# A change to a kernel

A Trainium2 kernel in raw Bass. Each change is traced through the code before it is run; then its result is given, and at the end why.

## The inputs

From the reference program:

~~~python
kernel_name = 'mk_pixart_seq_d4_seqx_r8_1f26ae'
~~~

The reference program's inputs, by name, type and shape:

~~~text
x: float32 [4, 256, 128]
cond_1024: float32 [4, 128]
ctx_1024: float32 [4, 1601, 128]
L0_xcond_ln_gamma: float32 [128]
L0_xcond_ln_beta: float32 [128]
L0_xcond_Wq: float32 [128, 128]
L0_xcond_Wk: float32 [128, 128]
L0_xcond_Wv: float32 [128, 128]
L0_xcond_router_W: float32 [384, 3]
L0_xcond_router_b: float32 [3]
L0_xcond_e_w1: float32 [3, 384, 256]
L0_xcond_e_b1: float32 [3, 256]
L0_xcond_e_w2: float32 [3, 256, 128]
L0_xcond_e_b2: float32 [3, 128]
L0_xcond_gate_w1: float32 [384, 128]
L0_xcond_gate_b1: float32 [128]
L0_xcond_gate_w2: float32 [128, 128]
L0_xcond_gate_b2: float32 [128]
L0_xcond_out_w: float32 [128, 128]
L0_xcond_out_b: float32 [128]
L1_xcond_ln1_g: float32 [128]
L1_xcond_ln1_b: float32 [128]
L1_xcond_aff1_w: float32 [128, 256]
L1_xcond_aff1_b: float32 [256]
L1_xcond_ln2_g: float32 [128]
L1_xcond_ln2_b: float32 [128]
L1_xcond_aff2_w: float32 [128, 256]
L1_xcond_aff2_b: float32 [256]
L1_xcond_sa_qw: float32 [128, 128]
L1_xcond_sa_qb: float32 [128]
L1_xcond_sa_kw: float32 [128, 128]
L1_xcond_sa_kb: float32 [128]
L1_xcond_sa_vw: float32 [128, 128]
L1_xcond_sa_vb: float32 [128]
L1_xcond_sa_ow: float32 [128, 128]
L1_xcond_sa_ob: float32 [128]
L1_xcond_ca_qw: float32 [128, 128]
L1_xcond_ca_qb: float32 [128]
L1_xcond_ca_kw: float32 [128, 128]
L1_xcond_ca_kb: float32 [128]
L1_xcond_ca_vw: float32 [128, 128]
L1_xcond_ca_vb: float32 [128]
L1_xcond_ca_ow: float32 [128, 128]
L1_xcond_ca_ob: float32 [128]
L1_xcond_ffn_w1: float32 [128, 512]
L1_xcond_ffn_b1: float32 [512]
L1_xcond_ffn_w2: float32 [512, 128]
L1_xcond_ffn_b2: float32 [128]
L2_xcond_ln1_w: float32 [256, 128]
L2_xcond_ln1_b: float32 [256]
L2_xcond_ln2_w: float32 [256, 128]
L2_xcond_ln2_b: float32 [256]
L2_xcond_ln3_w: float32 [256, 128]
L2_xcond_ln3_b: float32 [256]
L2_xcond_qkv_w: float32 [384, 128]
L2_xcond_sa_out_w: float32 [128, 128]
L2_xcond_q_w: float32 [128, 128]
L2_xcond_k_w: float32 [128, 128]
L2_xcond_v_w: float32 [128, 128]
L2_xcond_ca_out_w: float32 [128, 128]
L2_xcond_ffn_w1: float32 [512, 128]
L2_xcond_ffn_b1: float32 [512]
L2_xcond_ffn_w2: float32 [128, 512]
L2_xcond_ffn_b2: float32 [128]
L3_xcond_w_ada: float32 [128, 1152]
L3_xcond_b_ada: float32 [1152]
L3_xcond_w_qkv: float32 [128, 384]
L3_xcond_b_qkv: float32 [384]
L3_xcond_w_so: float32 [128, 128]
L3_xcond_b_so: float32 [128]
L3_xcond_w_q: float32 [128, 128]
L3_xcond_b_q: float32 [128]
L3_xcond_w_kv: float32 [128, 256]
L3_xcond_b_kv: float32 [256]
L3_xcond_w_co: float32 [128, 128]
L3_xcond_b_co: float32 [128]
L3_xcond_w_m1: float32 [128, 1024]
L3_xcond_b_m1: float32 [1024]
L3_xcond_w_m2: float32 [512, 128]
L3_xcond_b_m2: float32 [128]
~~~

## The kernel

This version passes the check below. Parts that the changes do not touch are left out, as marked.

~~~python
import numpy as np
import concourse.bass as bass
from concourse import mybir
F32 = mybir.dt.float32
BF16 = mybir.dt.bfloat16
ALU = mybir.AluOpType
ACT = mybir.ActivationFunctionType
AX = mybir.AxisListType
P = 128
D = 128
HEADS, HD = 16, 8
GROUP = 4
GROUPS = HEADS // GROUP
BATCHES, TOK, CTX = 4, 256, 1601
PAIR = 2
N = PAIR * TOK
CTX_TILES = -(-CTX // P)
SHIFT, WIN = 32, 64
TOPK = 16
# ... lines 20 to 24 left out
SCALE = float(np.float32(1.0) / np.sqrt(np.float32(HD)))
LOW = -3.0e38
BY_DIM = np.array([(h, d) for d in range(HD) for h in range(HEADS)])
BY_GROUP = np.array([(GROUP * g + j, d) for g in range(GROUPS) for d in range(HD) for j in range(GROUP)])
# ... lines 29 to 65 left out
class SemaphoreSet:
    def __init__(self, nc, name, n):
        self.sems = [nc.alloc_semaphore(f"{name}{i}") for i in range(n)]
        self.range = range(self.sems[0].num, self.sems[0].num + n)
        self.used = 0
    def take(self, n=1):
        got = self.sems[self.used:self.used + n]
        self.used += n
        return got[0] if n == 1 else got
def build_program(nc, x_in, ctx_in, cond_in, weights_in, modw_in, bias_in, const_in, rope_in, out, last_stage=99):
# ... lines 76 to 80 left out
    ident = sb("ident", [P, P])
# ... lines 82 to 88 left out
    tmp_a = sb("tmp_a", [P, N])
# ... lines 90 to 96 left out
    k_room = sb("k_room", [P, 3 * GROUP * CTX], BF16)
    values = sb("values", [P, PAIR * CTX_TILES, VROW])
    attn_tok = sb("attn_tok", [P, PAIR, 2, D])
    attn = sb("attn", [P, N])
    heads_out = sb("heads_out", [P, TOK])
# ... lines 102 to 104 left out
    neg_parts = sb("neg_parts", [P, 2, 2, 3, GROUP], BF16)
    neg_rows = [sb(f"neg_rows{i}", [24, P], BF16) for i in range(2)]
    sums_inv = sb("sums_inv", [P, 2, GROUP])
    shared = sb("shared", [P, 9920])
    slots = [k_room[:, i * GROUP * CTX:(i + 1) * GROUP * CTX] for i in range(3)]
    slots.append(shared[:, 9920 - GROUP * CTX // 2:9920].bitcast(BF16))
    k_stack = [v.rearrange("p (j n) -> p j n", j=GROUP) for v in slots]
    k_tokens = k_room[:, 0:HEADS * N].rearrange("p (h n) -> p h n", h=HEADS)
    def part(first, shape):
        size = int(np.prod(shape))
        v = shared[:, first:first + size]
# ... lines 116 to 127 left out
    probs = [part(1024 * i, [GROUP, TOK]) for i in range(4)]
# ... lines 129 to 131 left out
    v0 = part(PAIR * CTX, [PAIR * CTX_TILES, D])
    probs0 = [part(PAIR * CTX + PAIR * CTX_TILES * D + TOK * i, [TOK]) for i in range(3)]
    neg_row0 = shared[0:1, 7424:7424 + N]
    untaken = [part(CTX * i, [CTX]) for i in range(2)]
    weight_e = [part(CTX * (2 + i), [CTX]) for i in range(2)]
    probs_t = [part(4 * CTX + CTX_TILES * P * i, [CTX_TILES, P]) for i in range(2)]
    best = sb("best", [P, 2, TOPK + 1])
    ps = nc.alloc_psum_tensor("ps", [P, 8, 512], F32)
# ... lines 140 to 142 left out
    def bias(name, i=0):
# ... lines 144 to 155 left out
    def tile_rows(t):
        return min(P, CTX - t * P)
    def load_constants():
        s, other = semaphores()
        loaded, cond_loaded, filled, silu_done, mod_ready, biased, step = [s.take() for _ in range(7)]
        with nc.Block() as block:
            @block.sync
            def _(sp):
# ... lines 164 to 167 left out
                sp.dma_start(ident[:, :], const_in[:, 0:P]).then_inc(loaded, 16)
# ... lines 169 to 182 left out
            def _(dve):
# ... lines 184 to 186 left out
                dve.tensor_copy(ident16[:, :], ident[:, :])
# ... lines 188 to 211 left out
    def load_pair(pair):
        s, other = semaphores()
        loaded, copied, made = s.take(), s.take(), s.take()
        with nc.Block() as block:
# ... lines 216 to 223 left out
            def _(dve):
# ... lines 225 to 228 left out
                for i, name in enumerate(("1aff1", "1aff2")):
                    for b in range(PAIR):
                        dve.tensor_scalar(lnw[:, i, b, 0:1], modc(name, b, 0), bias(f"1g{i + 1}"), None, ALU.mult)
                        dve.scalar_tensor_tensor(lnw[:, i, b, 1:2], modc(name, b, 0), bias(f"1b{i + 1}"),
# ... lines 233 to 255 left out
    def layer_norm(eps, affine):
# ... lines 257 to 259 left out
        with nc.Block() as block:
# ... lines 261 to 269 left out
            def _(act):
                act.wait_ge(centred, 1)
                act.activation(tmp_b[:, :], tmp_a[:, :], ACT.Square).then_inc(squared, 1)
                act.wait_ge(var_ready, 1)
                act.wait_ge(mean_ready, 1)
                act.activation(tmp_b[:, :], var, ACT.Sqrt, bias=eps_col[eps]).then_inc(root_done, 1)
            @block.vector
            def _(dve):
                dve.wait_ge(mean_ready, 1)
                dve.tensor_tensor(tmp_a[:, :], x[:, :], mean, ALU.subtract).then_inc(centred, 1)
# ... lines 280 to 283 left out
                dve.tensor_tensor(tmp_a[:, :], tmp_a[:, :], tmp_b[:, :], ALU.mult).then_inc(scaled, 1)
                dve.wait_ge(scaled, 1)
                for b in range(PAIR):
                    scale, shift = affine(b)
                    dve.tensor_scalar(normed[:, b * TOK:(b + 1) * TOK], tmp_a[:, b * TOK:(b + 1) * TOK],
                                      scale, shift, ALU.mult, ALU.add).then_inc(done, 1)
    def dense(jobs):
        s, other = semaphores()
        product_ready, emptied = s.take(), s.take()
        with nc.Block() as block:
# ... lines 294 to 297 left out
            def _(pe):
                for i, (terms, dst, func, b) in enumerate(jobs):
                    if i >= 4:
                        pe.wait_ge(emptied, i - 3)
                    for k, (lhs, rhs) in enumerate(terms):
# ... lines 303 to 305 left out
            def _(act):
                for i, (terms, dst, func, b) in enumerate(jobs):
                    act.wait_ge(product_ready, i + 1)
                    act.activation(dst, ps[:, i % 4, 0:dst.shape[1]], func, bias=b).then_inc(emptied, 1)
    def add_to_x(terms, b_col, gate=None):
        s, other = semaphores()
        product_ready, gated, added = s.take(), s.take(), s.take()
        with nc.Block() as block:
# ... lines 314 to 317 left out
            def _(pe):
                for k, (lhs, rhs) in enumerate(terms):
# ... lines 320 to 322 left out
            def _(dve):
# ... lines 324 to 331 left out
                for b in range(PAIR):
                    cols = slice(b * TOK, (b + 1) * TOK)
                    dve.tensor_scalar(tmp_a[:, cols], ps[:, 0, cols], b_col, gate(b), ALU.add, ALU.mult) \
                        .then_inc(gated, 1)
                dve.wait_ge(gated, PAIR)
                dve.tensor_tensor(x[:, :], tmp_a[:, :], x[:, :], ALU.add).then_inc(added, 1)
    def project_heads(split_jobs, value_jobs, w_v, rope=False, load_rope=False, fourth_slot=False):
        s, other = semaphores()
        (proj_ready, exact_done, hi_done, rest_done, mid_done, lo_done, turned, rotated, v_ready, v_done,
         rope_loaded, filled) = [s.take() for _ in range(12)]
        with nc.Block() as block:
# ... lines 343 to 354 left out
            def _(pe):
                v_next = 0
                def value_group(i):
                    if i >= 2:
                        pe.wait_ge(v_done, i - 1)
                    for k, (src, tile) in enumerate(value_jobs[i]):
                        mm = pe.matmul(ps[0:src.shape[1], 4 + i % 2, k * D:(k + 1) * D], src, w_v, start=True, stop=True)
                    mm.then_inc(v_ready, 1)
                for c, (src, wk, wr, b, cos, sin, dst) in enumerate(split_jobs):
# ... lines 364 to 380 left out
            def _(act):
                v_next = 0
                def value_group(i):
                    act.wait_ge(v_ready, i + 1)
                    jobs = value_jobs[i]
                    rows, tile = jobs[0][0].shape[1], jobs[0][1]
                    dst = values[0:rows, tile:tile + len(jobs), 0:HEADS * VH] \
                        .rearrange("p t (h c) -> p t h c", c=VH)[:, :, :, 0:HD]
                    src = ps[0:rows, 4 + i % 2, 0:len(jobs) * D].rearrange("p (t h d) -> p t h d", t=len(jobs), d=HD)
                    for k in range(len(jobs)):
                        mm = act.copy(dst[:, k], src[:, k])
                    mm.then_inc(v_done, 1)
                for c, (src, wk, wr, b, cos, sin, dst) in enumerate(split_jobs):
                    n = src.shape[1]
                    if rope:
                        act.wait_ge(rotated, c + 1)
                        act.copy(dst[:, 0, :], split_f[:, c % 2, 0:n]).then_inc(hi_done, 1)
                    else:
                        act.wait_ge(proj_ready, c + 1)
                        if c >= 2:
                            act.wait_ge(rest_done, c - 1)
                        act.activation(split_f[:, c % 2, 0:n], ps[:, c % 2, 0:n], ACT.Identity, bias=b) \
                            .then_inc(exact_done, 1)
                        act.activation(dst[:, 0, :], ps[:, c % 2, 0:n], ACT.Identity, bias=b).then_inc(exact_done, 1)
# ... lines 405 to 411 left out
            def _(dve):
                if load_rope:
                    dve.wait_ge(rope_loaded, 16)
                for c, (src, wk, wr, b, cos, sin, dst) in enumerate(split_jobs):
# ... lines 416 to 426 left out
                    dve.tensor_tensor(rest, exact, dst[:, 0, :], ALU.subtract).then_inc(rest_done, 1)
                    dve.wait_ge(rest_done, c + 1)
# ... lines 429 to 442 left out
    def load_keys(sp, u, ring, terms, copies):
        b, g, slot = u // GROUPS, u % GROUPS, u % ring
        for i in range(3):
            sp.dma_start(k_stack[slot][8 * i:8 * i + 8, :, :],
                         k_parts[32 * g:32 * g + 32, i, b * CTX:(b + 1) * CTX]).then_inc(terms[slot], 16)
        sp.wait_ge(terms[slot], 48 * (u // ring + 1))
        for j in (1, 2):
            sp.dma_start(k_stack[slot][24 * j:24 * j + 24, :, :], k_stack[slot][0:24, :, :]) \
                .then_inc(copies[slot], 16)
    HALF = (CTX + 1) // 2
    def attention(kind, v_bias):
        s, other = semaphores()
        cross = kind == "cross"
        tiles = CTX_TILES if cross else 2
        units = PAIR * GROUPS
        steps = units * tiles
# ... lines 459 to 461 left out
        (st_ready, exp_done, pv_done, a_ready, max_done, small, neg_ready, neg_turned, rows_ready,
         o_copied, o_turned, normalised, all_turned, inverted, cleared) = [s.take() for _ in range(15)]
        chunks = {"cross": 16, "self": 2, "window": 1}[kind]
        smalls = 4 if cross else 3
        keys_of = tile_rows if cross else (lambda t: P)
        a_at = [round(chunks * t / tiles) for t in range(tiles + 1)]
        def key(rows, u, j, at, n):
            b, g = u // GROUPS, u % GROUPS
            if cross:
                return k_stack[u % 4][0:rows, j, at:at + n]
            return k_tokens[0:rows, 4 * g + j, b * TOK + at:b * TOK + at + n]
        def query(rows, u, j, at, n):
            b, g = u // GROUPS, u % GROUPS
            return q_stack[0:rows, 4 * g + j, b * TOK + at:b * TOK + at + n]
        with nc.Block() as block:
            @block.sync
            def _(sp):
                sp.sem_clear(other)
                def rows_out(u):
                    b, g = u // GROUPS, u % GROUPS
                    sp.wait_ge(rows_ready, u + 1)
                    for qt in range(2):
                        sp.dma_start(q_stack[96:99, 4 * g:4 * g + 4, b * TOK + qt * P:b * TOK + (qt + 1) * P],
                                     neg_rows[u % 2][12 * qt:12 * qt + 12, :]).then_inc(neg_loaded[u % 2], 16)
                if cross:
# ... lines 487 to 491 left out
                    for u in range(1, units):
                        rows_out(u)
                        if u + 3 < units:
                            sp.wait_ge(st_ready, 2 * tiles * u)
                            load_keys(sp, u + 3, 4, k_terms, k_copies)
                else:
                    load_token_keys(sp, k_terms[0], q_loaded)
                    for u in range(units):
                        rows_out(u)
            @block.tensor
            def _(pe):
                def phase_a(u, c):
# ... lines 504 to 509 left out
                    if cross:
                        r, half = c // 2, c % 2
                        j, qt = r // 2, r % 2
                        for col in range(0, HALF - half, 512):
                            width = min(512, HALF - half - col)
                            mm = pe.matmul(ps[:, bank + col // 512, 0:width], query(SCORE_ROWS, u, j, qt * P, P),
                                           key(SCORE_ROWS, u, j, half * HALF + col, width), start=True, stop=True)
                    elif kind == "self":
                        for i in range(4):
                            j, qt = (4 * c + i) // 2, i % 2
                            mm = pe.matmul(ps[:, bank + i // 2, (i % 2) * TOK:(i % 2 + 1) * TOK],
                                           query(SCORE_ROWS, u, j, qt * P, P), key(SCORE_ROWS, u, j, 0, TOK),
                                           start=True, stop=True)
                    else:
                        for r in range(8):
                            j, qt = r // 2, r % 2
                            for h in range(2):
                                at = qt * P + h * WIN
# ... lines 528 to 538 left out
                def scores_t(n):
# ... lines 540 to 542 left out
                    rows = keys_of(t)
                    for hp in range(2):
                        if n >= 1:
                            pe.wait_ge(exp_done, 2 * n - 1 + hp)
                        for i in range(2):
# ... lines 548 to 554 left out
                            else:
                                mm = pe.matmul(ps[0:rows, 4 + hp, i * TOK:(i + 1) * TOK],
                                               key(MAX_ROWS, u, j, t * P, rows), query(MAX_ROWS, u, j, 0, TOK),
                                               start=True, stop=True)
                        mm.then_inc(st_ready, 1)
                def weighted(n):
                    u, t = n // tiles, n % tiles
                    b, g = u // GROUPS, u % GROUPS
                    rows = keys_of(t)
                    pe.wait_ge(exp_done, 2 * (n + 1))
                    if t == 0 and u >= 1:
                        pe.wait_ge(normalised, u)
                    for j in range(4):
                        lhs = values[0:rows, b * tiles + t, (4 * g + j) * VH:(4 * g + j) * VH + 32]
                        if kind == "window":
                            mm = pe.matmul(ps[32 * j:32 * j + 32, 6, t * P:(t + 1) * P], lhs,
                                           probs[n % 4][:, j, 0:P], start=True, stop=True)
                        else:
                            mm = pe.matmul(ps[32 * j:32 * j + 32, 6, 0:TOK], lhs, probs[n % 4][0:rows, j, :],
                                           start=(t == 0), stop=(t == tiles - 1))
                    mm.then_inc(pv_done, 1)
                def turn_heads(u):
                    pe.wait_ge(o_copied, u + 1)
                    for qt in range(2):
                        mm = pe.transpose(ps[:, 6, TOK + qt * P:TOK + (qt + 1) * P], heads_out[:, qt * P:(qt + 1) * P],
                                          ident[:, :])
                    mm.then_inc(o_turned, 1)
# ... lines 582 to 584 left out
                for u in range(2 if cross else units):
# ... lines 586 to 589 left out
                if not cross:
                    turn_maxima(units - 1)
                for n in range(steps + 2):
# ... lines 593 to 595 left out
                    if n > tiles and n % tiles == 2 % tiles:
                        turn_heads((n - 2) // tiles - 1)
                    if cross and n < steps:
                        if u + 2 < units:
                            for c in range(a_at[t], a_at[t + 1]):
                                phase_a(u + 2, c)
                        if t == 1 and u + 1 < units:
                            turn_maxima(u + 1)
                    if n >= 2:
                        weighted(n - 2)
                turn_heads(units - 1)
                pe.wait_ge(normalised, units)
                for i in range(2 * PAIR):
                    mm = pe.transpose(ps[:, 0, i * P:(i + 1) * P], attn_tok[:, i // 2, i % 2, :], ident[:, :])
                mm.then_inc(all_turned, 1)
            @block.vector
            def _(dve):
# ... lines 613 to 642 left out
                    dve.wait_ge(small, k + 1)
                    dve.scalar_tensor_tensor(rest, m, -1.0, parts[:, :, 0, :], ALU.mult, ALU.subtract) \
                        .then_inc(small, 1)
                    dve.wait_ge(small, k + 2)
                    dve.tensor_copy(parts[:, :, 1, :], rest).then_inc(small, 1)
                    dve.wait_ge(small, k + 3)
                    dve.tensor_tensor(parts[:, :, 2, :], rest, parts[:, :, 1, :], ALU.subtract).then_inc(neg_ready, 1)
                def heads_to_tokens(u):
                    b, g = u // GROUPS, u % GROUPS
                    dve.wait_ge(o_turned, u + 1)
                    got = ps[:, 6, TOK:2 * TOK].rearrange("p (t j c) -> p t j c", t=2, j=GROUP)
                    dve.reciprocal(sums_inv[:, :, :], got[:, :, :, HD]).then_inc(inverted, 1)
                    dve.wait_ge(inverted, u + 1)
                    dst = attn_tok[:, b, :, 32 * g:32 * g + 32].rearrange("p t (j d) -> p t j d", j=GROUP)
                    inv = sums_inv[:, :, :].unsqueeze(3).to_broadcast([P, 2, GROUP, HD])
                    dve.tensor_tensor(dst, got[:, :, :, 0:HD], inv, ALU.mult).then_inc(normalised, 1)
                if kind == "window":
                    for i in range(4):
                        dve.memset(probs[i][:, :, 0:P], 0.0).then_inc(cleared, 1)
                if cross:
                    maxima_of(0)
                    maxima_of(1)
                    for u in range(units):
                        if u + 2 < units:
                            maxima_of(u + 2, u - 1 if u >= 1 else None)
                        elif u >= 1:
                            heads_to_tokens(u - 1)
                    heads_to_tokens(units - 1)
                else:
                    for u in range(units):
                        maxima_of(u)
                    for u in range(units):
                        heads_to_tokens(u)
            @block.scalar
            def _(act):
                def rows_of_maxima(u):
                    act.wait_ge(neg_turned, u + 1)
                    if u >= 2:
                        act.wait_ge(neg_loaded[u % 2], 32 * (u // 2))
                    act.copy(neg_rows[u % 2][:, :], ps[0:24, 7, 0:P // 2].bitcast(BF16)).then_inc(rows_ready, 1)
                def copy_heads(u):
                    act.wait_ge(pv_done, (u + 1) * tiles)
                    if u >= 1:
                        act.wait_ge(o_turned, u)
                    act.copy(heads_out[:, :], ps[:, 6, 0:TOK]).then_inc(o_copied, 1)
                if kind == "window":
                    act.wait_ge(cleared, 4)
                for u in range(1 if cross else units):
                    rows_of_maxima(u)
                for n in range(steps):
                    u, t = n // tiles, n % tiles
                    rows = keys_of(t)
                    if n >= 4:
                        act.wait_ge(pv_done, n - 3)
                    for hp in range(2):
                        act.wait_ge(st_ready, 2 * n + hp + 1)
                        if kind == "window":
                            for h in range(2):
                                half = slice(h * WIN, (h + 1) * WIN)
                                src = ps[half, 4 + hp, 0:2 * WIN].rearrange("p (j q) -> p j q", j=2)
                                e = act.activation(probs[n % 4][half, 2 * hp:2 * hp + 2, half], src,
                                                   ACT.Exp, scale=SCALE)
                        else:
                            src = ps[0:rows, 4 + hp, :].rearrange("p (j q) -> p j q", j=2)
                            e = act.activation(probs[n % 4][0:rows, 2 * hp:2 * hp + 2, :], src,
                                               ACT.Exp, scale=SCALE)
                        e.then_inc(exp_done, 1)
                    if t == 1 and u >= 1:
                        copy_heads(u - 1)
                    if cross and t == 1 and u + 1 < units:
                        rows_of_maxima(u + 1)
                copy_heads(units - 1)
                act.wait_ge(all_turned, 1)
                b_ap = 0.0 if v_bias is None else v_bias
                act.activation(attn[:, :], ps[:, 0, :], ACT.Identity, bias=b_ap).then_inc(o_copied, 1)
    def top_attention(v_bias):
        s, other = semaphores()
        q_loaded = s.take()
        k_terms, k_copies = s.take(3), s.take(3)
        (s_ready, top8, taken8, top16, taken16, e_done, rest_done, weight_done, t_ready, t_copied,
# ... lines 723 to 730 stand in the diff
            def _(sp):
                sp.sem_clear(other)
                load_keys(sp, 0, 3, k_terms, k_copies)
                load_queries(sp, q_loaded)
                for u in range(1, units):
                    if u >= 3:
                        sp.wait_ge(s_ready, 8 * (u - 2))
                    load_keys(sp, u, 3, k_terms, k_copies)
            @block.tensor
            def _(pe):
                def score_tile(i):
                    u, r = i // 8, i % 8
                    b, g, slot, j, qt = u // GROUPS, u % GROUPS, u % 3, r // 2, r % 2
                    if r == 0:
                        pe.wait_ge(k_copies[slot], 32 * (u // 3 + 1))
                    if i >= 1:
                        pe.wait_ge(e_done, i)
                    for col in range(0, CTX, 512):
                        width = min(512, CTX - col)
                        mm = pe.matmul(ps[:, col // 512, 0:width],
                                       q_stack[0:SCORE_ROWS, 4 * g + j, b * TOK + qt * P:b * TOK + (qt + 1) * P],
                                       k_stack[slot][0:SCORE_ROWS, j, col:col + width], start=True, stop=True)
# ... lines 753 to 796 stand in the diff
                    mm = pe.transpose(ps[:, 7, i * P:(i + 1) * P], attn_tok[:, i // 2, i % 2, :], ident[:, :])
                mm.then_inc(all_turned, 1)
            @block.vector
            def _(dve):
# ... lines 801 to 807 stand in the diff
                    inv = sums_inv[:, :, :].unsqueeze(3).to_broadcast([P, 2, GROUP, HD])
                    dve.tensor_tensor(dst, got[:, :, :, 0:HD], inv, ALU.mult).then_inc(normalised, 1)
                for i in range(total):
                    top, left = best[:, i % 2, :], untaken[i % 2]
                    dve.wait_ge(s_ready, i + 1)
                    if i >= 2:
                        dve.wait_ge(e_done, i - 1)
                        dve.wait_ge(rest_done, i - 1)
                    dve.max(top[:, 0:8], scores).then_inc(top8, 1)
                    if i >= 2:
                        dve.wait_ge(weight_done, i - 1)
                    dve.wait_ge(top8, i + 1)
                    dve.tensor_scalar(top[:, TOPK:TOPK + 1], top[:, 0:1], -SCALE, None, ALU.mult)
                    dve.match_replace(left, top[:, 0:8], scores, LOW).then_inc(taken8, 1)
                    dve.wait_ge(taken8, i + 1)
# ... lines 823 to 860 stand in the diff
                            .then_inc(rest_done, 1)
                copy_heads(units - 1)
                act.wait_ge(all_turned, 1)
                act.activation(attn[:, :], ps[:, 7, :], ACT.Identity, bias=v_bias).then_inc(o_copied, 1)
            @block.gpsimd
            def _(pool):
                for i in range(total):
                    pool.wait_ge(rest_done, i + 1)
                    pool.wait_ge(e_done, i + 1)
                    pool.tensor_tensor(weight_e[i % 2], weight_e[i % 2], untaken[i % 2], ALU.subtract) \
                        .then_inc(weight_done, 1)
    def project_prototypes():
        jobs = [([(w("0q"), normed[:, :])], tmp_a[:, :])]
        flat = ctx[:, :, :].rearrange("p b n -> p (b n)")
        k_flat = k0.rearrange("p b n -> p (b n)")
        for c in range(0, PAIR * CTX, 512):
            n = min(512, PAIR * CTX - c)
            jobs.append(([(w("0k"), flat[:, c:c + n])], k_flat[:, c:c + n]))
        for b in range(PAIR):
            for t in range(CTX_TILES):
                rows = tile_rows(t)
                jobs.append(([(ctx[:, b, t * P:t * P + rows], w("0v"))], v0[0:rows, b * CTX_TILES + t, :]))
        s, other = semaphores()
        product_ready, act_emptied, dve_emptied = s.take(), s.take(), s.take()
        with nc.Block() as block:
            @block.sync
            def _(sp):
                sp.sem_clear(other)
            @block.tensor
            def _(pe):
                for i, (terms, dst) in enumerate(jobs):
                    if i >= 4:
                        pe.wait_ge(act_emptied if i % 2 == 0 else dve_emptied, (i - 4) // 2 + 1)
                    lhs, rhs = terms[0]
                    pe.matmul(ps[0:dst.shape[0], i % 4, 0:dst.shape[1]], lhs, rhs, start=True, stop=True) \
                        .then_inc(product_ready, 1)
            @block.scalar
            def _(act):
                for i, (terms, dst) in enumerate(jobs):
                    if i % 2 == 0:
                        act.wait_ge(product_ready, i + 1)
                        act.copy(dst, ps[0:dst.shape[0], i % 4, 0:dst.shape[1]]).then_inc(act_emptied, 1)
            @block.vector
            def _(dve):
                for i, (terms, dst) in enumerate(jobs):
                    if i % 2 == 1:
                        dve.wait_ge(product_ready, i + 1)
                        dve.tensor_copy(dst, ps[0:dst.shape[0], i % 4, 0:dst.shape[1]]).then_inc(dve_emptied, 1)
    def prototype_attention():
        s, other = semaphores()
        (a_ready, max_done, neg_ready, neg_turned, row_ready, st_ready, exp_done, pv_done, batch_done, inverted,
         scaled) = [s.take() for _ in range(11)]
        scale0 = float(D) ** -0.5
        tiles = CTX_TILES
        with nc.Block() as block:
            @block.sync
            def _(sp):
                sp.sem_clear(other)
            @block.tensor
            def _(pe):
                for b in range(PAIR):
                    for r in range(4):
                        n = b * 4 + r
                        qt, half = r // 2, r % 2
                        bank = 2 * (n % 2)
                        if n >= 2:
                            pe.wait_ge(max_done, n - 1)
                        for col in range(0, HALF - half, 512):
                            width = min(512, HALF - half - col)
                            mm = pe.matmul(ps[:, bank + col // 512, 0:width],
                                           tmp_a[:, b * TOK + qt * P:b * TOK + (qt + 1) * P],
                                           k0[:, b, half * HALF + col:half * HALF + col + width], start=True, stop=True)
                        mm.then_inc(a_ready, 1)
                pe.wait_ge(neg_ready, 1)
                for i in range(4):
                    mm = pe.transpose(ps[0:1, 4, i * P:(i + 1) * P], max8[:, i:i + 1], ident[:, :])
                mm.then_inc(neg_turned, 1)
                pe.wait_ge(row_ready, 1)
                for n in range(PAIR * tiles + 1):
                    if n < PAIR * tiles:
                        b, t = n // tiles, n % tiles
                        rows = tile_rows(t)
                        if n >= 2:
                            pe.wait_ge(exp_done, n - 1)
                        st = ps[0:rows, n % 2, 0:TOK]
                        pe.matmul(st, k0[:, b, t * P:t * P + rows], tmp_a[:, b * TOK:(b + 1) * TOK],
                                  start=True, stop=False)
                        pe.matmul(st, ones[0:1, 0:rows], neg_row0[:, b * TOK:(b + 1) * TOK],
                                  start=False, stop=True).then_inc(st_ready, 1)
                    if n >= 1:
                        m = n - 1
                        b, t = m // tiles, m % tiles
                        rows = tile_rows(t)
                        pe.wait_ge(exp_done, n)
                        pe.matmul(ps[:, 4 + 2 * b, 0:TOK], v0[0:rows, m, :], probs0[m % 3][0:rows, :],
                                  start=(t == 0), stop=(t == tiles - 1))
                        pe.matmul(ps[:, 5 + 2 * b, 0:TOK], ones[0:rows, :], probs0[m % 3][0:rows, :],
                                  start=(t == 0), stop=(t == tiles - 1)).then_inc(pv_done, 1)
            @block.vector
            def _(dve):
# ... lines 961 to 972 left out
                for b in range(PAIR):
                    cols = slice(b * TOK, (b + 1) * TOK)
                    dve.wait_ge(pv_done, (b + 1) * tiles)
# ... lines 976 to 980 left out
            def _(act):
                for n in range(PAIR * tiles):
                    rows = tile_rows(n % tiles)
                    act.wait_ge(st_ready, n + 1)
                    if n >= 3:
                        act.wait_ge(pv_done, n - 2)
                    act.activation(probs0[n % 3][0:rows, :], ps[0:rows, n % 2, 0:TOK], ACT.Exp, scale=scale0) \
                        .then_inc(exp_done, 1)
    def route():
# ... lines 990 to 992 left out
        with nc.Block() as block:
# ... lines 994 to 1004 left out
            def _(dve):
# ... lines 1006 to 1012 left out
                dve.tensor_tensor(tmp_a[:, :], router_p[:, 0, :], router_p[:, 1, :], ALU.max).then_inc(step, 1)
                dve.wait_ge(step, 1)
                dve.tensor_tensor(tmp_a[:, :], tmp_a[:, :], router_p[:, 2, :], ALU.max).then_inc(step, 1)
                dve.wait_ge(step, 2)
                for e in range(3):
                    dve.tensor_tensor(router_p[:, e, :], router_p[:, e, :], tmp_a[:, :], ALU.subtract).then_inc(step, 1)
# ... lines 1019 to 1023 left out
                dve.reciprocal(tmp_a[:, :], tmp_b[:, :]).then_inc(step, 1)
                dve.wait_ge(step, 8)
                for e in range(3):
                    dve.tensor_tensor(router_p[:, e, :], router_p[:, e, :], tmp_a[:, :], ALU.mult).then_inc(step, 1)
            @block.scalar
            def _(act):
                for e in range(3):
                    act.wait_ge(step, 3 + e)
                    act.activation(router_p[:, e, :], router_p[:, e, :], ACT.Exp).then_inc(exp_done, 1)
    def hidden_of_experts():
        s, other = semaphores()
        product_ready, emptied = s.take(), s.take()
        with nc.Block() as block:
# ... lines 1037 to 1040 left out
            def _(pe):
                for i in range(7):
                    if i >= 4:
                        pe.wait_ge(emptied, 2 * (i - 3))
                    for k, rhs in enumerate((normed[:, :], attn[:, :])):
# ... lines 1046 to 1049 left out
            def _(act):
                for i in range(7):
                    act.wait_ge(product_ready, i + 1)
                    for b in range(PAIR):
                        cols = slice(b * TOK, (b + 1) * TOK)
                        col = modc("0gate1", b) if i == 6 else modc("0e1", b, i)
                        act.activation(hidden[:, i, cols], ps[:, i % 4, cols], ACT.Silu, bias=col).then_inc(emptied, 1)
    def mix_experts():
        s, other = semaphores()
        product_ready, gate_done, weighed, mixed, out_ready, gated, added = [s.take() for _ in range(7)]
        with nc.Block() as block:
# ... lines 1061 to 1064 left out
            def _(pe):
# ... lines 1066 to 1071 left out
                pe.matmul(ps[:, 4, :], w("0out"), tmp_a[:, :], start=True, stop=True).then_inc(out_ready, 1)
            @block.scalar
            def _(act):
                act.wait_ge(product_ready, 4)
                act.activation(tmp_b[:, :], ps[:, 3, :], ACT.Sigmoid, bias=bias("0gate2")).then_inc(gate_done, 1)
            @block.vector
            def _(dve):
                for e in range(3):
                    dve.wait_ge(product_ready, e + 1)
                    dst = tmp_a[:, :] if e == 0 else router_p[:, e, :]
                    dve.scalar_tensor_tensor(dst, ps[:, e, :], bias("0e2", e), router_p[:, e, :], ALU.add, ALU.mult) \
                        .then_inc(weighed, 1)
                for e in (1, 2):
# ... lines 1085 to 1087 left out
                    dve.tensor_tensor(tmp_a[:, :], tmp_a[:, :], router_p[:, e, :], ALU.add).then_inc(mixed, 1)
                dve.wait_ge(out_ready, 1)
                dve.wait_ge(gate_done, 1)
                dve.scalar_tensor_tensor(tmp_b[:, :], ps[:, 4, :], bias("0out"), tmp_b[:, :], ALU.add, ALU.mult) \
# ... lines 1092 to 1094 left out
    def swiglu():
        s, other = semaphores()
        product_ready, silu_done, multiplied = s.take(), s.take(), s.take()
        with nc.Block() as block:
# ... lines 1099 to 1113 left out
            def _(act):
                for c in range(4):
                    act.wait_ge(product_ready, 2 * c + 1)
                    act.activation(hidden[:, c, :], ps[:, (2 * c) % 4, :], ACT.Silu, bias=bias("3f1", c)) \
                        .then_inc(silu_done, 1)
            @block.vector
            def _(dve):
                for c in range(4):
                    dve.wait_ge(product_ready, 2 * c + 2)
                    dve.wait_ge(silu_done, c + 1)
                    dve.scalar_tensor_tensor(hidden[:, c, :], ps[:, (2 * c + 1) % 4, :], bias("3f1", 4 + c),
                                             hidden[:, c, :], ALU.add, ALU.mult).then_inc(multiplied, 1)
    ctx_flat = ctx[:, :, :].rearrange("p b n -> p (b n)")
    def self_jobs(src, layer, rope=False):
        jobs = []
        for n, dst in (("sq", q_parts[:, :, :]), ("sk", k_parts[:, :, 0:N])):
# ... lines 1130 to 1134 left out
            else:
                jobs.append((src, w(f"{layer}{n}"), None, bias(f"{layer}{n}"), None, None, dst))
        values_ = [[(src[:, i * P:(i + 1) * P], i) for i in range(4)]]
        return jobs, values_
    def cross_jobs(src, layer, rope=False):
# ... lines 1140 to 1142 left out
        else:
            jobs = [(src, w(f"{layer}cq"), None, bias(f"{layer}cq"), None, None, q_parts[:, :, :])]
        for b in range(PAIR):
            for c in range(0, CTX, 512):
# ... lines 1147 to 1151 left out
                else:
                    jobs.append((ctx[:, b, c:c + n], w(f"{layer}ck"), None, bias(f"{layer}ck"), None, None, dst))
        groups = []
        for b in range(PAIR):
            for first in range(0, CTX_TILES, 4):
                groups.append([(ctx[:, b, t * P:t * P + tile_rows(t)], b * CTX_TILES + t)
                               for t in range(first, min(first + 4, CTX_TILES))])
# ... lines 1159 to 1164 left out
    with nc.Fori(0, BATCHES // PAIR) as pair:
        first_turn = turn[0]
        load_pair(pair)
        layer_norm(1e-5, lambda b: (bias("0g"), bias("0b")))
# ... lines 1169 to 1173 left out
        if last_stage >= 1:
            layer_norm(1e-5, lambda b: (lnw[:, 0, b, 0:1], lnw[:, 0, b, 1:2]))
            project_heads(*self_jobs(normed[:, :], 1), w("1sv"))
            attention("self", bias("1sv"))
            add_to_x([(w("1so"), attn[:, :])], bias("1so"))
        if last_stage >= 2:
            project_heads(*cross_jobs(x[:, :], 1), w("1cv"), fourth_slot=True)
            attention("cross", bias("1cv"))
            add_to_x([(w("1co"), attn[:, :])], bias("1co"))
        if last_stage >= 3:
            layer_norm(1e-5, lambda b: (lnw[:, 1, b, 0:1], lnw[:, 1, b, 1:2]))
            dense([([(w("1f1", i), normed[:, :])], hidden[:, i, :], ACT.Gelu, bias("1f1", i)) for i in range(4)])
            add_to_x([(w("1f2", i), hidden[:, i, :]) for i in range(4)], bias("1f2"))
# ... lines 1187 to 1191 left out
        if last_stage >= 5:
# ... lines 1193 to 1197 left out
            dense([([(w("2f1", i), normed[:, :])], hidden[:, i, :], ACT.Gelu, bias("2f1", i)) for i in range(4)])
            add_to_x([(w("2f2", i), hidden[:, i, :]) for i in range(4)], bias("2f2"))
        if last_stage >= 6:
            layer_norm(1e-6, lambda b: (modc("3ada", b, 1), modc("3ada", b, 0)))
            project_heads(*self_jobs(normed[:, :], 3), w("3sv"))
            attention("window", bias("3sv"))
            add_to_x([(w("3so"), attn[:, :])], bias("3so"), lambda b: modc("3ada", b, 2))
        if last_stage >= 7:
            layer_norm(1e-6, lambda b: (modc("3ada", b, 4), modc("3ada", b, 3)))
            project_heads(*cross_jobs(normed[:, :], 3), w("3cv"))
            top_attention(bias("3cv"))
            add_to_x([(w("3co"), attn[:, :])], bias("3co"), lambda b: modc("3ada", b, 5))
        if last_stage >= 8:
            layer_norm(1e-6, lambda b: (modc("3ada", b, 7), modc("3ada", b, 6)))
            swiglu()
            add_to_x([(w("3f2", i), hidden[:, i, :]) for i in range(4)], bias("3f2"), lambda b: modc("3ada", b, 8))
# ... lines 1214 to 1288 left out
def kernel(**inputs):
# ... lines 1290 to 1297 left out
    got = np.asarray(r.results[0]["out_0"])
    return np.roll(got.transpose(0, 2, 1).reshape(BATCHES, TOK, D), SHIFT, axis=1)
~~~

## The check

Each version is built for the chip and then run in the instruction-level simulator with its race detector on. The run must end, and the outputs must be finite and agree with the reference within bounds. A version can fail by a data race, a semaphore race, a deadlock, NaN or inf, wrong values, a read of memory that it has not written, or a refusal by the build. The simulator fills memory that was never written with NaN and refuses most reads of bytes that still belong to an earlier tile. The race detector takes semaphore waits and drains, with what follows from them, as order. Queue order serves between TensorE's matmuls and transposes, except in the row-tile case below; on another engine it does not order a compute instruction's write after an earlier compute instruction's read, whatever the distance. It also counts as data races, when nothing orders them, two engines on one PSUM bank and 32-partition quadrant, reads included; two matmuls from different row tiles of one tiling mode into one bank and quadrant; and two Pool instructions in which different Q7 cores both read or both write the same 16 partitions, the cores being counted from each operand's start partition. A wait on an engine's compute instruction covers its earlier compute instructions. Most reads of SBUF or PSUM bytes last written under another tensor's name are refused, padding included.

## Change 1, to the kernel above

~~~diff
--- before.py
+++ after.py
@@ -723,8 +723,13 @@
          pv_done, o_copied, o_turned, inv_done, normalised, all_turned) = [s.take() for _ in range(16)]
         units = PAIR * GROUPS
         total = units * 8
-        quads = [(q, min(4, CTX_TILES - q)) for q in range(0, CTX_TILES, 4)]
-        nq = len(quads)
+        def turned_at(t):
+            if t < 8:
+                return ps[:, 4 + t // 4, (t % 4) * P:(t % 4 + 1) * P]
+            return ps[:, 7, (t - 8) * P:(t - 7) * P] if t < 12 else ps[:, 3, P:2 * P]
+        turned_heads = ps[:, 3, 2 * P:4 * P]
+        def sums(u):
+            return ps[:, 6, (u % 2) * TOK:(u % 2 + 1) * TOK]
         scores = ps[:, 0:4, :].rearrange("p a b -> p (a b)")[:, 0:CTX]
         with nc.Block() as block:
             @block.sync
@@ -753,44 +758,45 @@
                     mm.then_inc(s_ready, 1)
                 def turn_weights(i):
                     pe.wait_ge(weight_done, i + 1)
-                    for q, (first, count) in enumerate(quads):
-                        n = i * nq + q
-                        if n >= 2:
-                            pe.wait_ge(t_copied, n - 1)
-                        for k in range(count):
-                            t = first + k
-                            rows = tile_rows(t)
-                            mm = pe.transpose(ps[0:rows, 4 + n % 2, k * P:(k + 1) * P],
-                                              weight_e[i % 2][:, t * P:t * P + rows], ident[:, :])
-                        mm.then_inc(t_ready, 1)
+                    if i >= 1:
+                        pe.wait_ge(t_copied, 2 * i)
+                    for t in range(CTX_TILES):
+                        rows = tile_rows(t)
+                        mm = pe.transpose(turned_at(t)[0:rows, :], weight_e[i % 2][:, t * P:t * P + rows], ident[:, :])
+                        if t == 7:
+                            mm.then_inc(t_ready, 1)
+                    mm.then_inc(t_ready, 1)
                 def weighted(i):
                     u, r = i // 8, i % 8
                     b, g, j, qt = u // GROUPS, u % GROUPS, r // 2, r % 2
-                    pe.wait_ge(t_copied, (i + 1) * nq)
-                    if r == 0 and u >= 1:
-                        pe.wait_ge(normalised, u)
+                    pe.wait_ge(t_copied, 2 * (i + 1))
+                    if r == 0 and u >= 2:
+                        pe.wait_ge(o_copied, u - 1)
                     for t in range(CTX_TILES):
                         rows = tile_rows(t)
                         h = 4 * g + j
-                        mm = pe.matmul(ps[32 * j:32 * j + 32, 6, qt * P:(qt + 1) * P],
+                        mm = pe.matmul(sums(u)[32 * j:32 * j + 32, qt * P:(qt + 1) * P],
                                        values[0:rows, b * CTX_TILES + t, h * VH:h * VH + 32],
                                        probs_t[i % 2][0:rows, t, :], start=(t == 0), stop=(t == CTX_TILES - 1))
                     mm.then_inc(pv_done, 1)
                 def turn_heads(u):
                     pe.wait_ge(o_copied, u + 1)
+                    if u >= 1:
+                        pe.wait_ge(normalised, u)
                     for qt in range(2):
-                        mm = pe.transpose(ps[:, 6, TOK + qt * P:TOK + (qt + 1) * P], heads_out[:, qt * P:(qt + 1) * P],
+                        mm = pe.transpose(turned_heads[:, qt * P:(qt + 1) * P], heads_out[:, qt * P:(qt + 1) * P],
                                           ident[:, :])
                     mm.then_inc(o_turned, 1)
                 pe.wait_ge(q_loaded, 16 * 9)
-                for i in range(total + 2):
+                for i in range(total + 3):
                     if i < total:
                         score_tile(i)
-                    if i > 2 and (i - 2) % 8 == 0:
-                        turn_heads((i - 2) // 8 - 1)
-                    if i >= 2:
+                    if 2 <= i < total + 2:
                         turn_weights(i - 2)
-                        weighted(i - 2)
+                    if i > 3 and (i - 3) % 8 == 0:
+                        turn_heads((i - 3) // 8 - 1)
+                    if i >= 3:
+                        weighted(i - 3)
                 turn_heads(units - 1)
                 pe.wait_ge(normalised, units)
                 for i in range(2 * PAIR):
@@ -801,7 +807,7 @@
                 def heads_to_tokens(u):
                     b, g = u // GROUPS, u % GROUPS
                     dve.wait_ge(o_turned, u + 1)
-                    got = ps[:, 6, TOK:2 * TOK].rearrange("p (t j c) -> p t j c", t=2, j=GROUP)
+                    got = turned_heads.rearrange("p (t j c) -> p t j c", t=2, j=GROUP)
                     dve.reciprocal(sums_inv[:, :, :], got[:, :, :, HD]).then_inc(inv_done, 1)
                     dve.wait_ge(inv_done, u + 1)
                     dst = attn_tok[:, b, :, 32 * g:32 * g + 32].rearrange("p t (j d) -> p t j d", j=GROUP)
@@ -823,38 +829,38 @@
                     dve.max(top[:, 8:16], left).then_inc(top16, 1)
                     dve.wait_ge(top16, i + 1)
                     dve.match_replace(left, top[:, 8:16], left, LOW).then_inc(taken16, 1)
-                    if i % 8 == 1 and i > 8:
+                    if i % 8 == 4 and i > 11:
                         heads_to_tokens(i // 8 - 1)
                 heads_to_tokens(units - 1)
             @block.scalar
             def _(act):
                 def copy_turned(i):
-                    for q, (first, count) in enumerate(quads):
-                        n = i * nq + q
-                        rows = tile_rows(first)
-                        act.wait_ge(t_ready, n + 1)
-                        if q == 0 and i >= 2:
-                            act.wait_ge(pv_done, i - 1)
-                        act.copy(probs_t[i % 2][0:rows, first:first + count, :],
-                                 ps[0:rows, 4 + n % 2, 0:count * P].rearrange("p (t q) -> p t q", t=count)) \
-                            .then_inc(t_copied, 1)
+                    act.wait_ge(t_ready, 2 * i + 1)
+                    if i >= 2:
+                        act.wait_ge(pv_done, i - 1)
+                    act.copy(probs_t[i % 2][:, 0:8, :], ps[:, 4:6, :].rearrange("p a (t q) -> p (a t) q", t=4)) \
+                        .then_inc(t_copied, 1)
+                    act.wait_ge(t_ready, 2 * i + 2)
+                    act.copy(probs_t[i % 2][:, 8:12, :], ps[:, 7, :].rearrange("p (t q) -> p t q", t=4))
+                    rows = tile_rows(12)
+                    act.copy(probs_t[i % 2][0:rows, 12, :], turned_at(12)[0:rows, :]).then_inc(t_copied, 1)
                 def copy_heads(u):
                     act.wait_ge(pv_done, 8 * (u + 1))
                     if u >= 1:
                         act.wait_ge(o_turned, u)
-                    act.copy(heads_out[:, :], ps[:, 6, 0:TOK]).then_inc(o_copied, 1)
-                for i in range(total + 1):
+                    act.copy(heads_out[:, :], sums(u)).then_inc(o_copied, 1)
+                for i in range(total + 2):
                     if i < total:
                         top, left = best[:, i % 2, :], untaken[i % 2]
                         act.wait_ge(taken8, i + 1)
                         if i >= 2:
-                            act.wait_ge(t_ready, (i - 1) * nq)
+                            act.wait_ge(t_ready, 2 * (i - 1))
                         act.activation(weight_e[i % 2], scores, ACT.Exp, bias=top[:, TOPK:TOPK + 1], scale=SCALE) \
                             .then_inc(e_done, 1)
-                    if i >= 9 and i % 8 == 1 and i < total:
+                    if i >= 2:
+                        copy_turned(i - 2)
+                    if i >= 11 and i % 8 == 3 and i < total:
                         copy_heads(i // 8 - 1)
-                    if i >= 1:
-                        copy_turned(i - 1)
                     if i < total:
                         act.wait_ge(taken16, i + 1)
                         act.activation(left, left, ACT.Exp, bias=top[:, TOPK:TOPK + 1], scale=SCALE) \
~~~

### Trace

1. Hunks, all in `top_attention`.
- H1: `quads` and `nq` go. New views are `turned_at(t)` (banks 4, 5, 7, and bank 3 columns 128:256), `turned_heads` (bank 3 columns 256:512) and `sums(u)` (bank 6, half `u % 2`).
- H2: `turn_weights` does 13 transposes with two `t_ready` increments. `weighted` writes `sums(u)` with new waits. `turn_heads` writes `turned_heads` and waits on `normalised`. The PE loop runs to `total + 3` with new lags.
- H3: `heads_to_tokens` reads `turned_heads`.
- H4: `heads_to_tokens` is called at `i % 8 == 4`. `copy_turned` has three copies and two `t_copied` increments. `copy_heads` reads `sums(u)`. The ACT loop runs to `total + 2` with new lags.

2. Numbers. CTX_TILES = 13, `tile_rows(12)` = 1601 − 1536 = 65, units = 8, total = 64. `scores` covers 1601 columns: banks 0 to 2 in full, and bank 3 columns 0:65. Bank 3 now also holds `turned_at(12)` and `turned_heads`. The three column ranges are disjoint but share one bank. The Trainium skill's page "PSUM — Partial Sum Buffer" states that two engines on one bank and quadrant collide even on disjoint columns, and even when both read.

3. Queue orders, with S = `score_tile`, T = `turn_weights`, H = `turn_heads`, W = `weighted`.
- PE: S0, S1, S2, T0, S3, T1, W0, S4, T2, W1, and so on. H0 comes at i = 11, before W8.
- ACT: exp0, rest0, exp1, rest1, exp2, copy_turned(0), rest2, exp3, copy_turned(1), and so on. `copy_heads(0)` comes at i = 11, after copy_turned(9).
- DVE: per i it runs `max` on `scores`, `match_replace` on `scores` (`taken8`), then the second pair on `left`.

4. Do the counts agree? T(i) raises `t_ready` to 2i+1 and 2i+2, and copy_turned(i) waits for exactly those values. `t_copied` reaches 2i+2 after copy_turned(i), which matches `pe.wait_ge(t_copied, 2 * (i + 1))` in W(i) and `2 * i` in T(i). exp(i) waits `t_ready >= 2 * (i - 1)`, which is all of T(i−2), the last reader of `weight_e[i % 2]`. On the last trip T63 runs at i = 65 and W63 at i = 66, and copy_turned(63) runs at ACT i = 65. The final values are 128 and 128.

5. Is there a cycle on the first trips? T0 needs `weight_done >= 1`, which needs rest0 and exp0; both come early on ACT. exp2 needs `taken8 >= 3` (after S2) and T0. S3 needs exp2. T1 needs `weight_done >= 2` and copy_turned(0), which follows exp2. W0 needs the same copy. DVE i = 2 needs `weight_done >= 1`. copy_turned(2) needs `pv_done >= 1`, W0, which PE issues before T2. All of these can be met.

6. Is there a cycle at the unit boundary? At PE i = 11 the order is S11, T9, H0, W8. H0 waits `o_copied >= 1`. `copy_heads(0)` at ACT i = 11 follows exp11 (needs S11, T9 and `taken8 >= 12`) and copy_turned(9) (needs T9 and W7), and it waits `pv_done >= 8`, W7 at PE i = 10. None of these needs H0. DVE calls `heads_to_tokens(0)` after trip 12, and H0 precedes S12. H1 at i = 19 needs `normalised >= 1`, which was given at DVE i = 12. At the end, H6 runs at i = 59, `copy_heads(6)` at ACT 59 and `heads_to_tokens(6)` at DVE 60. The i = 67 trip does not exist, so H7 is the trailing call, and `copy_heads(7)` needs only W63 and H6. No deadlock arises.

7. Bank 3, first shared use: T0 against DVE trip 2. PE runs S2 (`s_ready` = 3) and then T0, whose t = 12 transpose writes `ps[0:65, 3, 128:256]`, quadrants 0 to 2. DVE trip 2 waits `s_ready >= 3`, `e_done >= 1` and `rest_done >= 1`, then runs `dve.max(top[:, 0:8], scores)`, which reads bank 3 columns 0:65 on all partitions.
- Does DVE wait for T0? It never waits on `t_ready`. `s_ready >= 3` covers S2 and earlier PE work, and T0 comes later. `e_done >= 1` and `rest_done >= 1` are exp0 and rest0, which precede T0.
- Does T0 wait for DVE trip 2? Its only wait is `weight_done >= 1`. Through pool(0), rest0 and `taken16 >= 1`, that covers DVE trip 0. S2's wait `e_done >= 2` covers DVE trip 1 up to `taken8` = 2. Nothing reaches trip 2.

The transpose into bank 3 and the `max` and `match_replace` reads of bank 3 are therefore unordered. They are on different engines, in the same bank and quadrants 0 to 2. The check counts this as a data race, and it repeats for T(i−2) against DVE trip i for every i from 2 to 63. The unchanged code kept these transposes in banks 4 and 5.

8. Bank 3, second pair: copy_turned(0) reads `turned_at(12)` on ACT after exp2. S3 waits only `e_done >= 3`, which is exp2, and its last matmul writes `ps[:, 3, 0:65]`. The ACT read and the PE write have no order between them, so this is a second bank conflict. It comes later than the one in step 7.

9. Bank 3, third pair: H0 writes `turned_heads` after `o_copied >= 1`, which covers exp11 and copy_turned(9), and so DVE's score reads of trip 11. That part is ordered. `heads_to_tokens(0)` then reads bank 3 after DVE trip 12, while S13 waits only on exp12. It can overlap S13, T10 and exp12, which gives further conflicts.

10. Bank 6: `copy_heads(0)` reads half 0 after W7, and W8 comes after H0, which waits `o_copied >= 1`. The read therefore falls between W7 and W8 and is ordered. The `start=True` flag clears only written-bits, and the other half is finished data. `heads_out` is rewritten only after `o_turned >= u`.

11. Banks 4, 5 and 7: the first copy reads banks 4 and 5 after `t_ready` 2i+1 while PE goes on in banks 7 and 3, which are different banks. T(i+1) waits for both copies. The final transposes into bank 7 follow W63's wait `t_copied >= 128`. The copies read only written rows (128 for t < 12, 65 for t = 12). The shapes are [128, 8, 128] and [128, 4, 128], all fp32 from PSUM to SBUF on ACT, which is legal. The first copy spans two banks, as the `scores` read on ACT spans four. `probs_t[i % 2]` is rewritten after `pv_done >= i - 1`, which is W(i−2), its last reader.

12. Weighing. The semaphore counts match, no cycle exists, no unwritten bytes are read, and nothing shows a build refusal. The unordered pairs in bank 3 exist on every schedule, since no chain of waits links them. The first one met is T0's transpose of tile 12 against DVE's read of `scores` in trip 2, in the last attention stage of the first pair. The forecast is a data race by PSUM bank conflict.

Verdict before the run: it fails with a data race (chance of passing: 3 in 100).

### Result

The version failed with a data race.

~~~text
PsumBankConflict: PSUM bank conflict (core 0): DVE READ(ps) and the earlier PE WRITE(ps) both use PSUM bank 3, partitions 0-31, and nothing orders them: the earlier instruction is PE instruction #3437 and engine DVE is only synchronized with PE instructions through #3424.
Prior Instruction I-9765 :  PE Matmult out=[dt.float32@ps_set+1664:[[4096, 65], [1, 128]]] in=[dt.float32@ident_set:[[128, 128], [1, 128]], dt.float32@shared_set+4738:[[9920, 128], [1, 65]]] start_tensor_calc=True stop_tensor_calc=True is_transpose=True tile_size=(128, 128) tile_position=(0, 0)  update:S[odd15]++1
Current Instruction I-11984 : DVE Max wait:S[odd13]>=1 out=[dt.float32@best_set:[[34, 128], [1, 8]]] in=[dt.float32@ps_set:[[4096, 128], [1, 1601]]]  update:S[odd8]++1
~~~

## Trying a fix

Step 7 of the trace found this fault. The PE write at ps+1664 is bank 3, column 128, 65 rows: tile 12. The DVE `Max` reads 1601 columns; DVE knows PE only through #3424, the write is #3437. Steps 8 and 9 name other bank 3 pairs, so tile 12 and `turned_heads` must both leave it.

~~~diff
--- before.py
+++ after.py
@@ -727,6 +727,6 @@
             if t < 8:
                 return ps[:, 4 + t // 4, (t % 4) * P:(t % 4 + 1) * P]
-            return ps[:, 7, (t - 8) * P:(t - 7) * P] if t < 12 else ps[:, 3, P:2 * P]
-        turned_heads = ps[:, 3, 2 * P:4 * P]
+            return ps[:, 7, (t - 8) * P:(t - 7) * P] if t < 12 else ps[:, 4, 0:P]
+        turned_heads = ps[:, 7, 0:TOK]
         def sums(u):
             return ps[:, 6, (u % 2) * TOK:(u % 2 + 1) * TOK]
@@ -761,6 +761,10 @@
                     if i >= 1:
                         pe.wait_ge(t_copied, 2 * i)
+                    if i > 8 and i % 8 == 2:
+                        pe.wait_ge(normalised, i // 8)
                     for t in range(CTX_TILES):
                         rows = tile_rows(t)
+                        if t == 12:
+                            pe.wait_ge(t_copied, 2 * i + 1)
                         mm = pe.transpose(turned_at(t)[0:rows, :], weight_e[i % 2][:, t * P:t * P + rows], ident[:, :])
                         if t == 7:
@@ -851,4 +855,6 @@
                     act.copy(heads_out[:, :], sums(u)).then_inc(o_copied, 1)
                 for i in range(total + 2):
+                    if i >= 2:
+                        copy_turned(i - 2)
                     if i < total:
                         top, left = best[:, i % 2, :], untaken[i % 2]
@@ -858,6 +864,4 @@
                         act.activation(weight_e[i % 2], scores, ACT.Exp, bias=top[:, TOPK:TOPK + 1], scale=SCALE) \
                             .then_inc(e_done, 1)
-                    if i >= 2:
-                        copy_turned(i - 2)
                     if i >= 11 and i % 8 == 3 and i < total:
                         copy_heads(i // 8 - 1)
~~~

Bank 3 keeps only scores. Tile 12 reuses bank 4 after `t_copied >= 2 * i + 1`; bank 7 is copied before H0, and T10 waits for `normalised`. The new risk is deadlock: exp(i) needs all of T(i-2), so `copy_turned` now precedes it. T10 needs DVE trip 12, which needs S12 and earlier work only. The counts still end at 128, so a pass is likely unless another bank pair was missed. Chance of passing: 88 in 100.

The patched version passed the check.

The pass confirms that the moves and new waits together leave no race or deadlock that the check finds; no hunk was run alone, and nothing was run on a chip. The patch cures the fault: bank 3 holds only scores. The try's "must both leave it" is too strict: waits that order every cross-engine pair on bank 3 would also satisfy the rule. It gives up the unbroken run of 13 transposes, and the order in which `copy_turned` followed the `Exp` into `weight_e`. The wait for `normalised` in `turn_heads` is now redundant, since T10, T18 and so on already wait for it.

## Why change 1 failed

The rule comes from the message and from the Trainium skill, "PSUM — Partial Sum Buffer": two engines may not use one bank and quadrant unordered, even on disjoint columns. By that page a chip raises `PSUM_COLLISION` and colliding reads mostly return wrong data, so an overlap would do harm (not run on a chip). The original kernel had the same `max`, but its transposes of the weights went into banks 4 and 5.

The trace in hindsight. Step 7 decided it, on the bank overlap of step 2, and named the reported pair. The message lists partitions 0-31; the 65 rows also reach quadrants 1 and 2. The further bank 3 pairs of steps 8 and 9 were not reported, as the check stopped first; the patched version has neither, since ACT reads tile 12 from bank 4 and DVE reads `turned_heads` from bank 7. Step 11 argued the two-bank ACT copy from the `scores` read; the patched version keeps that copy and passes. Freedom from deadlock (steps 5 and 6) is not shown for the failing version, whose run stopped at the race.

To carry over. When a change places a new PSUM output in the spare columns of a partly used bank, list every engine that touches that bank and quadrant, and find a chain of semaphore waits or drains for each cross-engine pair. Disjoint columns give no protection.
